# A change to a kernel

A Trainium2 kernel in Tile. Each change is traced through the code before it is run; then its result is given, and at the end why.

## The inputs

From the reference program:

~~~python
kernel_name = 'mk_prb_d1_jaxref_r2_11a9bf'
_drawn_inputs = setup_inputs
def setup_inputs(seed: int=0):
    np.random.seed(seed)
    _w = jnp.asarray
    def _L0_attn_setup():
        import jax, jax.numpy as jnp
        import numpy as np
        B, S, E = (2, 1024, 512)
        H, W_SIZE = (16, 128)
        D = E // H
        key = jax.random.key(seed)
        ks = jax.random.split(key, 7)
        std = 1.0 / np.sqrt(E)
        return {'x': jax.random.normal(ks[0], (B, S, E), dtype=jnp.float32), 'Wq': jax.random.normal(ks[1], (E, E), dtype=jnp.float32) * std, 'bq': jax.random.normal(ks[2], (E,), dtype=jnp.float32) * std, 'Wk': jax.random.normal(ks[3], (E, E), dtype=jnp.float32) * std, 'bk': jax.random.normal(ks[4], (E,), dtype=jnp.float32) * std, 'Wv': jax.random.normal(ks[5], (E, E), dtype=jnp.float32) * std, 'bv': jax.random.normal(ks[6], (E,), dtype=jnp.float32) * std}
    _L0_attn_in = _L0_attn_setup()
    def _L0_ffn_setup():
        import math
        import jax, jax.numpy as jnp
        import numpy as np
        CAPACITY_FACTOR = 1.25
        key = jax.random.key(seed)
        ks = jax.random.split(key, 5)
        B, S, H, F, E = (4, 2048, 512, 512, 32)
        scale_in = 1.0 / math.sqrt(H)
        scale_mid = 1.0 / math.sqrt(F)
        return {'x': jax.random.normal(ks[0], (B, S, H), dtype=jnp.float32), 'w_router': jax.random.normal(ks[1], (H, E), dtype=jnp.float32) * scale_in, 'w_gate': jax.random.normal(ks[2], (E, H, F), dtype=jnp.float32) * scale_in, 'w_up': jax.random.normal(ks[3], (E, H, F), dtype=jnp.float32) * scale_in, 'w_down': jax.random.normal(ks[4], (E, F, H), dtype=jnp.float32) * scale_mid}
    _L0_ffn_in = _L0_ffn_setup()
    _d = {'L0_attn_x': _L0_attn_in['x'], 'L0_attn_Wq': _L0_attn_in['Wq'], 'L0_attn_bq': _L0_attn_in['bq'], 'L0_attn_Wk': _L0_attn_in['Wk'], 'L0_attn_bk': _L0_attn_in['bk'], 'L0_attn_Wv': _L0_attn_in['Wv'], 'L0_attn_bv': _L0_attn_in['bv'], 'L0_ffn_w_router': _L0_ffn_in['w_router'], 'L0_ffn_w_gate': _L0_ffn_in['w_gate'], 'L0_ffn_w_up': _L0_ffn_in['w_up'], 'L0_ffn_w_down': _L0_ffn_in['w_down']}
    _x0 = _d['L0_attn_x']
    _d['L0_attn_x'] = jax.random.normal(jax.random.fold_in(jax.random.key(seed), 1), (8, 1024, 512), dtype=_x0.dtype)
    del _x0
    return _d
def setup_inputs(seed=0):
    import zlib
    import numpy as np
    out = dict(_drawn_inputs(seed))
    spreads = {}
    factors = {'L0_attn_Wq': 2.833, 'L0_attn_bq': 8.0, 'L0_attn_bk': 8.0, 'L0_attn_bv': 8.0}
    for name, (base, spread) in spreads.items():
        noise = np.random.default_rng([zlib.crc32(name.encode()), seed]).standard_normal(out[name].shape)
        drawn = base * np.exp(spread * noise) if base else spread * noise
        out[name] = jnp.asarray(drawn.astype(out[name].dtype))
    for name, factor in factors.items():
        out[name] = (out[name] * factor).astype(out[name].dtype)
    return out
~~~

## The kernel

This version passes the check below.

~~~python
from contextlib import ExitStack
import concourse.bass as bass
import concourse.tile as tile
from concourse import mybir
from concourse.masks import make_identity
from concourse._compat import with_exitstack
F32 = mybir.dt.float32
F32R = mybir.dt.float32r
I32 = mybir.dt.int32
AF = mybir.ActivationFunctionType
ALU = mybir.AluOpType
AX = mybir.AxisListType
PSUM = bass.MemoryType.PSUM
DRAM = bass.MemoryType.DRAM
P = 128
D = 32
LN_EPS = 1e-5
STEP, STEP1 = 5200.0, 7500.0
FAR = float(1 << 22)
@with_exitstack
def kernel_body(
    ctx: ExitStack,
    tc: tile.TileContext,
    x: bass.AP,
    wqkv: list,
    bqk: bass.AP,
    bv: bass.AP,
    w_router: bass.AP,
    w_gate: bass.AP,
    w_up: bass.AP,
    w_down: bass.AP,
    out: bass.AP,
    B: int,
):
    nc = tc.nc
    T, E = x.shape
    S = T // B
    NE = w_router.shape[1]
    FF = w_gate.shape[2]
    NT = S // P
    KC = E // P
    FC = FF // P
    NCK = E // D
    TPB = P // NCK
    U = 512
    NU = T // U
    PU = U // P
    HS = NT // 2
    C = -(-5 * T // (4 * NE))
    QN = -(-C // P)
    QROWS = [min(P, C - q * P) for q in range(QN)]
    ROWS = P * NE * QN
    scale = D ** -0.5
    const = ctx.enter_context(tc.tile_pool(name="const", bufs=1))
    dram = ctx.enter_context(tc.tile_pool(name="dram", bufs=1, space=DRAM))
    xn_d = dram.tile([T, E], F32, name="xn_d")
    tab_d = dram.tile([ROWS, 2], I32, name="tab_d")
    ident = const.tile([P, P], F32, name="ident")
    make_identity(nc, ident)
    ones = const.tile([P, P], F32, name="ones")
    nc.gpsimd.memset(ones, 1.0)
    eps = const.tile([P, 1], F32, name="eps")
    nc.gpsimd.memset(eps, LN_EPS)
    mask = const.tile([P, 3 * P], F32, name="mask")
    nc.gpsimd.memset(mask, 1.0)
    nc.gpsimd.affine_select(
        out=mask[:, 0:P], in_=mask[:, 0:P], pattern=[[1, P]], compare_op=ALU.is_ge,
        fill=0.0, base=0, channel_multiplier=-1,
    )
    nc.gpsimd.affine_select(
        out=mask[:, 2 * P :], in_=mask[:, 2 * P :], pattern=[[-1, P]], compare_op=ALU.is_gt,
        fill=0.0, base=0, channel_multiplier=1,
    )
    tri = mask[:, 0:P]
    eid = const.tile([P, NE], F32, name="eid")
    nc.gpsimd.iota(
        eid, pattern=[[1, NE]], base=-NE, channel_multiplier=0, allow_small_or_imprecise_dtypes=True
    )
    pair = const.tile([P, B * NT, 2], I32, name="pair")
    pair_f = pair.bitcast(F32)
    nc.gpsimd.iota(pair[:, :, 0], pattern=[[P, B * NT]], base=0, channel_multiplier=1)
    row_i = const.tile([P, B * NT], I32, name="row_i")
    count = const.tile([P, NE], F32, name="count")
    nc.gpsimd.memset(count, 0.0)
    far_keys = const.tile([P, HS, 2, 2], F32, name="far_keys")
    nc.gpsimd.memset(far_keys, float(S - 3 * P - 1))
    nc.gpsimd.memset(far_keys[:, 0, :, 0], float(S - 2 * P - 1))
    nc.gpsimd.memset(far_keys[:, HS - 1, :, 1], float(S - 2 * P - 1))
    tab = const.tile([P, NE * QN, 2], I32, name="tab")
    nc.gpsimd.memset(tab, 0)
    nc.gpsimd.iota(tab[:, :, 0], pattern=[[1, NE * QN]], base=T, channel_multiplier=NE * QN)
    tab_rows = tab_d.rearrange("(p r) c -> p r c", p=P)
    def load_raw(pool, w, name):
        t = pool.tile([P, KC, E], F32, tag="raw", name=f"raw_{name}")
        nc.sync.dma_start(out=t, in_=w.rearrange("(k p) f -> p k f", p=P))
        return t
    def split(pool, tag, name, raw):
        hi = pool.tile([P, KC, E], F32R, tag=f"{tag}h", name=f"{name}_h")
        lo = pool.tile([P, KC, E], F32R, tag=f"{tag}l", name=f"{name}_l")
        for h in range(2):
            ks = slice(h * KC // 2, (h + 1) * KC // 2)
            nc.scalar.copy(hi[:, ks], raw[:, ks])
            nc.vector.tensor_sub(lo[:, ks], raw[:, ks], hi[:, ks].bitcast(F32))
        return hi, lo
    with ExitStack() as ph:
        wp = ph.enter_context(tc.tile_pool(name="wqkv", bufs=1))
        xp = ph.enter_context(tc.tile_pool(name="xp", bufs=2))
        xtp = ph.enter_context(tc.tile_pool(name="xtp", bufs=1))
        stg = ph.enter_context(tc.tile_pool(name="stg", bufs=2))
        stk = ph.enter_context(tc.tile_pool(name="stk", bufs=2))
        vp = ph.enter_context(tc.tile_pool(name="vp", bufs=2))
        prob = ph.enter_context(tc.tile_pool(name="prob", bufs=2))
        ptp = ph.enter_context(tc.tile_pool(name="ptp", bufs=1))
        rout = ph.enter_context(tc.tile_pool(name="rout", bufs=1))
        small = ph.enter_context(tc.tile_pool(name="small", bufs=3))
        ps_s = ph.enter_context(tc.tile_pool(name="ps_s", bufs=3, space=PSUM))
        ps_t = ph.enter_context(tc.tile_pool(name="ps_t", bufs=2, space=PSUM))
        ps_o = ph.enter_context(tc.tile_pool(name="ps_o", bufs=1, space=PSUM))
        ps_m = ph.enter_context(tc.tile_pool(name="ps_m", bufs=2, space=PSUM))
        waiting = []
        turn = [0]
        def later(fn, turns):
            waiting.append((turn[0] + turns, fn))
        def tick():
            turn[0] += 1
            for item in [w for w in waiting if w[0] <= turn[0]]:
                waiting.remove(item)
                item[1]()
        mv_of = {}
        def stats(b, tiles):
            if b not in mv_of:
                mv_of[b] = small.tile([P, NT, 2], F32, tag="mv", name=f"mv_{b}", bufs=2)
            for t in tiles:
                xt = xp.tile([P, E], F32, tag="x", name=f"xs_{b}_{t}")
                nc.sync.dma_start(out=xt, in_=x[b * S + t * P : b * S + (t + 1) * P, :])
                yield
                st = small.tile([P, 6], F32, tag="st", name=f"st_{b}_{t}")
                nc.vector.bn_stats(st, xt)
                nc.vector.bn_aggr(mv_of[b][:, t, :], st)
                yield
            ts = slice(tiles[0], tiles[-1] + 1)
            nc.scalar.activation(mv_of[b][:, ts, 1], mv_of[b][:, ts, 1], AF.Sqrt, bias=eps)
            nc.vector.reciprocal(mv_of[b][:, ts, 1], mv_of[b][:, ts, 1])
            yield
        def norm(b, tiles):
            mv = mv_of[b]
            for t in tiles:
                rows = slice(b * S + t * P, b * S + (t + 1) * P)
                xt = xp.tile([P, E], F32, tag="x", name=f"xl_{b}_{t}")
                nc.sync.dma_start(out=xt, in_=x[rows, :])
                yield
                xn = xp.tile([P, E], F32, tag="xn", name=f"xn_{b}_{t}")
                nc.vector.tensor_scalar(
                    xn, xt, mv[:, t, 0:1], mv[:, t, 1:2], ALU.subtract, ALU.mult
                )
                nc.gpsimd.tensor_add(xt, xt, xn)
                yield
                nc.sync.dma_start(out=xn_d[rows, :], in_=xn)
                nc.sync.dma_start(out=out[rows, :], in_=xt)
                yield
        def layer_norm(b, tiles):
            yield from stats(b, tiles)
            yield from norm(b, tiles)
        TR, MM = 109, 216
        w_sb = []
        routes = []
        lg_of = {}
        qk_of, v_of = {}, {}
        def project(u):
            b, n0 = u * U // S, u * U % S // P
            xh = xtp.tile([P, KC, U], F32R, tag="xh", name=f"xh_{u}")
            xl = xtp.tile([P, KC, U], F32R, tag="xl", name=f"xl_{u}")
            def load_xn(t):
                xn = xp.tile([P, E], F32, tag="xr", name=f"xr_{u}_{t}")
                nc.sync.dma_start(out=xn, in_=xn_d[u * U + t * P : u * U + (t + 1) * P, :])
                xns.append(xn)
            xns = []
            for t in range(2):
                load_xn(t)
            yield 0
            for t in range(PU):
                xn = xns[t]
                pt = ps_m.tile([P, KC, P], F32, tag="m", name=f"ptx_{u}_{t}")
                for k in range(KC):
                    nc.tensor.transpose(pt[:, k, :], xn[:, k * P : (k + 1) * P], ident)
                ts = slice(t * P, (t + 1) * P)
                nc.scalar.copy(xh[:, :, ts], pt)
                nc.vector.tensor_sub(xl[:, :, ts], pt, xh[:, :, ts].bitcast(F32))
                if t + 2 < PU:
                    load_xn(t + 2)
                yield KC * TR
            qk_of[u] = []
            for i in range(2):
                qk_d = dram.tile([2, E, U], F32, name=f"qk_{u}_{i}")
                qk_of[u].append(qk_d)
                wh, wl = w_sb[i]
                for cb in range(KC):
                    fs = slice(cb * P, (cb + 1) * P)
                    pm = ps_m.tile([P, U], F32, tag="m", name=f"pm_{u}_{i}_{cb}")
                    for k in range(KC):
                        for j, (l, r) in enumerate(((wh, xh), (wh, xl), (wl, xh))):
                            nc.tensor.matmul(
                                pm, l[:, k, fs], r[:, k, :],
                                start=(k == 0 and j == 0), stop=(k == KC - 1 and j == 2),
                            )
                        if k == KC - 1:
                            st = stg.tile([P, 2, U], F32R, tag="st", name=f"st_{u}_{i}_{cb}")
                            bias = bqk_sb[:, i, cb : cb + 1]
                            nc.scalar.activation(st[:, 0], pm, AF.Identity, bias=bias)
                            nc.vector.scalar_tensor_tensor(
                                st[:, 1], pm, bias, st[:, 0].bitcast(F32), ALU.add, ALU.subtract
                            )
                            later(lambda o=qk_d[:, fs, :].rearrange("h p t -> p h t"), s=st.bitcast(F32):
                                  nc.sync.dma_start(out=o, in_=s), 2)
                        yield 3 * MM
            wh, wl = w_sb[2]
            v_d = dram.tile([U, E], F32, name=f"v_{u}")
            v_of[u] = v_d
            for t in range(PU):
                ts = slice(t * P, (t + 1) * P)
                pm = ps_m.tile([P, E], F32, tag="m", name=f"pv_{u}_{t}")
                for k in range(KC):
                    for j, (l, r) in enumerate(((xh, wh), (xh, wl), (xl, wh))):
                        nc.tensor.matmul(
                            pm, l[:, k, ts], r[:, k, :],
                            start=(k == 0 and j == 0), stop=(k == KC - 1 and j == 2),
                        )
                    if k == KC - 1:
                        vs = stg.tile([P, E], F32, tag="vs", name=f"vs_{u}_{t}", bufs=1)
                        nc.vector.tensor_tensor(vs, pm, bv_sb, ALU.add)
                        later(lambda o=v_d[ts, :], s=vs: nc.sync.dma_start(out=o, in_=s), 2)
                    yield 3 * MM
            if b not in lg_of:
                lg_of[b] = rout.tile([P, NT, NE], F32, tag="lg", name=f"lg_{b}", bufs=2)
            pl = ps_m.tile([2 * NE, U], F32, tag="m", name=f"pl_{u}")
            for k in range(KC):
                for j, r in enumerate((xh, xl)):
                    nc.tensor.matmul(
                        pl, wr_sb[:, k, :], r[:, k, :],
                        start=(k == 0 and j == 0), stop=(k == KC - 1 and j == 1),
                    )
                if k % 2:
                    yield 4 * MM
            lt = stg.tile([2 * NE, U], F32, tag="vs", name=f"lt_{u}", bufs=1)
            nc.scalar.copy(lt, pl)
            yield 0
            pg = ps_m.tile([P, PU, 2, NE], F32, tag="m", name=f"pg_{u}")
            for t in range(PU):
                nc.tensor.transpose(
                    pg[:, t].rearrange("p h e -> p (h e)"), lt[:, t * P : (t + 1) * P],
                    ident[: 2 * NE, : 2 * NE],
                )
            lg = lg_of[b][:, n0 : n0 + PU, :]
            nc.scalar.copy(lg, pg[:, :, 1, :])
            nc.vector.tensor_tensor(lg, lg, pg[:, :, 0, :], ALU.add)
            yield PU * TR
            if n0 + PU == NT:
                routes.append(route(b))
        def route(b):
            lg = lg_of.pop(b)
            def wide(v):
                return v.unsqueeze(2).to_broadcast([P, NT, NE])
            red = small.tile([P, NT], F32, tag="red", name=f"red_{b}")
            nc.vector.tensor_reduce(red, lg, AX.X, ALU.max)
            pr = rout.tile([P, NT, NE], F32, tag="pr", name=f"pr_{b}")
            nc.vector.tensor_tensor(pr, lg, wide(red), ALU.subtract)
            yield
            nc.scalar.activation(pr, pr, AF.Exp)
            yield
            nc.vector.tensor_reduce(red, pr, AX.X, ALU.add)
            nc.vector.reciprocal(red, red)
            nc.vector.tensor_tensor(pr, pr, wide(red), ALU.mult)
            gate = small.tile([P, NT], F32, tag="gate", name=f"gate_{b}")
            nc.vector.tensor_reduce(gate, pr, AX.X, ALU.max)
            cols = slice(b * NT, (b + 1) * NT)
            nc.gpsimd.tensor_copy(pair_f[:, cols, 1], gate)
            hot = rout.tile([P, NT, NE], F32, tag="hot", name=f"hot_{b}")
            eids = eid.unsqueeze(1).to_broadcast([P, NT, NE])
            nc.vector.tensor_tensor(hot, pr, wide(gate), ALU.is_equal)
            yield
            nc.vector.tensor_tensor(hot, hot, eids, ALU.mult)
            top = small.tile([P, NT], F32, tag="top", name=f"top_{b}")
            nc.vector.tensor_reduce(top, hot, AX.X, ALU.min)
            nc.vector.tensor_tensor(hot, eids, wide(top), ALU.is_equal)
            yield
            before = rout.tile([P, NT, NE], F32, tag="before", name=f"before_{b}")
            nc.gpsimd.tensor_copy(before[:, 0, :], count)
            for t in range(1, NT):
                nc.gpsimd.tensor_add(before[:, t, :], before[:, t - 1, :], hot[:, t - 1, :])
            nc.gpsimd.tensor_add(count, before[:, NT - 1, :], hot[:, NT - 1, :])
            yield
            yield
            ps = ps_m.tile([P, NT, NE], F32, tag="m", name=f"pos_{b}")
            psf = ps.rearrange("p t e -> p (t e)")
            nc.tensor.matmul(psf, tri, hot.rearrange("p t e -> p (t e)"), start=True, stop=False)
            nc.tensor.matmul(psf, ones, before.rearrange("p t e -> p (t e)"), start=False, stop=True)
            nc.vector.tensor_tensor(hot, hot, ps, ALU.mult)
            pos = small.tile([P, NT], F32, tag="pos", name=f"pos_{b}")
            nc.vector.tensor_reduce(pos, hot, AX.X, ALU.add)
            yield
            nq = NE * QN
            row = small.tile([P, NT], F32, tag="row", name=f"row_{b}")
            nc.vector.tensor_scalar(row, top, float(QN), float(NE * QN - nq), ALU.mult, ALU.add)
            nc.vector.scalar_tensor_tensor(row, pos, float(nq), row, ALU.mult, ALU.add)
            far = small.tile([P, NT], F32, tag="far", name=f"far_{b}")
            for q in range(1, QN):
                nc.vector.tensor_scalar(
                    far, pos, q * P + 0.5, float(1 - P * nq), ALU.is_gt, ALU.mult
                )
                nc.vector.tensor_add(row, row, far)
            nc.vector.tensor_scalar(far, pos, C + 0.5, FAR, ALU.is_gt, ALU.mult)
            nc.vector.tensor_add(row, row, far)
            nc.vector.tensor_copy(row_i[:, cols], row)
            yield
            for t in range(b * NT, (b + 1) * NT):
                nc.gpsimd.indirect_dma_start(
                    out=tab_d[:, :],
                    out_offset=bass.IndirectOffsetOnAxis(ap=row_i[:, t : t + 1], axis=0),
                    in_=pair[:, t, :],
                    in_offset=None,
                    bounds_check=ROWS - 1,
                    oob_is_err=False,
                )
                yield
        class Pair:
            pass
        def g_of(s, g):
            h, t = g // 2, g % 2 * HS + s
            return h, t, max(t - 1, 0), min(t + 2, NT)
        def fetch(n):
            u, t = n // PU, n % PU
            pr = Pair()
            pr.n = n
            pr.raw = []
            for i, parts in enumerate(((0, 0, 1), (0, 1, 0))):
                raw = stk.tile([3 * D, NCK, P], F32, tag="raw", name=f"raw_{n}_{i}")
                src = qk_of[u][i][:, :, t * P : (t + 1) * P].rearrange("h (c d) t -> h d c t", d=D)
                for s, part in enumerate(parts):
                    nc.sync.dma_start(out=raw[s * D : (s + 1) * D], in_=src[part])
                pr.raw.append(raw)
            pr.v = vp.tile([P, 2 * NT, D], F32, tag="v", name=f"v_{n}", bufs=3)
            nc.sync.dma_start(
                out=pr.v,
                in_=v_of[u][t * P : (t + 1) * P, :].rearrange(
                    "(hb ti) (c d) -> (ti c) hb d", ti=TPB, d=D
                ),
            )
            return pr
        def relay(pr, piece):
            i, h = piece % 2, piece // 2
            if h == 0:
                o = stk.tile([3 * D, 2 * NT, P], F32R, tag=f"qk{i}", name=f"qk_{pr.n}_{i}")
                pr.qk.append(o)
            src = pr.raw[i].rearrange("p c (hb ti) -> p hb ti c", ti=TPB)
            dst = pr.qk[i].rearrange("p hb (ti c) -> p hb ti c", ti=TPB)
            hs = slice(h * NT, (h + 1) * NT)
            nc.vector.tensor_copy(dst[:, hs], src[:, hs])
        def far_values(pr):
            v4 = pr.v.rearrange("p (h t) d -> p t h d", h=2)
            rest = vp.tile([P, HS, 2, 2, D], F32, tag="rest", name=f"rest_{pr.n}", bufs=1)
            def r(t):
                return rest[:, t % HS, :, t // HS, :]
            add = nc.gpsimd.tensor_add
            nc.gpsimd.tensor_copy(r(NT - 3), v4[:, NT - 1])
            for t in range(NT - 4, -1, -1):
                add(r(t), r(t + 1), v4[:, t + 2])
            nc.gpsimd.tensor_copy(r(NT - 2), v4[:, 0])
            for t in range(2, NT - 2):
                add(r(t), r(t), r(NT - 2))
                add(r(NT - 2), r(NT - 2), v4[:, t - 1])
            add(r(NT - 1), r(NT - 2), v4[:, NT - 3])
            pr.rest = rest
        def far_sums(pr):
            ps = ps_m.tile([P, HS * 4 * D], F32, tag="m", name=f"psr_{pr.n}")
            nc.tensor.matmul(
                ps, ones, pr.rest.rearrange("p s h f d -> p (s h f d)"), start=True, stop=True
            )
            pr.rs = vp.tile([P, HS * 4, D], F32, tag="rs", name=f"rs_{pr.n}")
            nc.scalar.copy(pr.rs, ps.rearrange("p (a d) -> p a d", d=D))
        W3 = 3 * P
        def scores(pr, s, g):
            h, t, j0, j1 = g_of(s, g)
            w = (j1 - j0) * P
            if g == 0:
                pr.p[s] = prob.tile([P, 4, W3 + 1], F32, tag="p", name=f"p_{pr.n}_{s}", bufs=3)
                nc.gpsimd.memset(pr.p[s][:, :, W3 : W3 + 1], 0.0)
                pr.mx[s] = small.tile([P, 4], F32, tag="mx", name=f"mx_{pr.n}_{s}")
            ps = ps_s.tile([P, W3], F32, tag="s", name=f"s_{pr.n}_{s}_{g}")
            nc.tensor.matmul(
                ps[:, :w], pr.qk[0][:, h * NT + t, :], pr.qk[1][:, h * NT + j0 : h * NT + j1, :],
                start=True, stop=True,
            )
            m0 = (j0 - t + 1) * P
            nc.vector.tensor_tensor_reduce(
                pr.p[s][:, g, W3 - w : W3], ps[:, :w], mask[:, m0 : m0 + w],
                scale=scale, scalar=0.0, op0=ALU.mult, op1=ALU.max,
                accum_out=pr.mx[s][:, g : g + 1],
            )
            if g == 3:
                nm = small.tile([P, 4], F32, tag="nm", name=f"nm_{pr.n}_{s}")
                nc.vector.tensor_scalar_mul(nm, pr.mx[s], -1.0)
                pr.nm[s] = nm
        def exps(pr, s, g):
            _, _, j0, j1 = g_of(s, g)
            w = (j1 - j0) * P
            pg = pr.p[s][:, g, W3 - w : W3 + 1]
            nc.scalar.activation(
                pg, pg, AF.Exp, bias=pr.nm[s][:, g : g + 1], accum_out=pr.den[:, s * 4 + g : s * 4 + g + 1]
            )
            if g == 3:
                nc.gpsimd.tensor_copy(pr.em[:, s * 4 : s * 4 + 4], pr.p[s][:, :, W3])
        PTN = [2, 3, 3, 2, 1]
        def roles(s):
            yield -1, (s - 1 if s else HS), (2 if s > 1 else s), (range(4) if s else (1, 3))
            yield 0, s, (0, 1, 1, 1)[s], range(4)
            yield 1, s + 1, 0, (range(4) if s < HS - 1 else (0, 2))
        def transposed(pr, s, r):
            dj, k, place, gs = list(roles(s))[r]
            if pr.pT is None:
                pr.pT = [
                    ptp.tile([P, 4, n * P], F32, tag=f"pT{i}", name=f"pT_{pr.n}_{i}")
                    for i, n in enumerate(PTN)
                ]
            pt = ps_t.tile([P, 4, P], F32, tag="t", name=f"t_{pr.n}_{s}_{r}")
            for g in gs:
                _, t, j0, j1 = g_of(s, g)
                c = W3 - (j1 - t - dj) * P
                nc.tensor.transpose(pt[:, g, :], pr.p[s][:, g, c : c + P], ident)
            g0, gd = gs[0], gs[1] - gs[0]
            o = pr.pT[k][:, g0::gd, place * P : (place + 1) * P]
            if r == 1:
                nc.vector.tensor_copy(o, pt[:, g0::gd, :])
            else:
                nc.scalar.copy(o, pt[:, g0::gd, :])
        def values(pr, k):
            if pr.o is None:
                pr.o = ps_o.tile([P, HS * P], F32, tag="o", name=f"o_{pr.n}")
            n = PTN[k]
            for g in range(4):
                h, half = g // 2, g % 2
                j = k + half * HS if k < HS else HS - half
                q0 = max(k - 1, 0) if k < HS else (HS - 1) * (1 - half)
                nc.tensor.matmul(
                    pr.o[g * D : (g + 1) * D, q0 * P : (q0 + n) * P],
                    pr.v[:, h * NT + j, :], pr.pT[k][:, g, :],
                    start=(k == 0), stop=(k == HS), skip_group_check=True,
                    tile_position=(0, g * D),
                )
        def finish_a(pr):
            pr.oT = vp.tile([P, HS * P], F32, tag="oT", name=f"oT_{pr.n}", bufs=1)
            nc.scalar.copy(pr.oT, pr.o)
            den = pr.den
            ef = small.tile([P, HS * 4], F32, tag="ef", name=f"ef_{pr.n}")
            nc.gpsimd.tensor_tensor(ef, pr.em, far_keys.rearrange("p s h f -> p (s h f)"), ALU.mult)
            nc.gpsimd.tensor_add(den, den, ef)
            pr.rd = small.tile([P, HS * 4], F32, tag="rd", name=f"rd_{pr.n}")
            nc.vector.reciprocal(pr.rd, den)
            wide = [P, HS * 4, D]
            nc.gpsimd.tensor_tensor(pr.rs, pr.rs, pr.em.unsqueeze(2).to_broadcast(wide), ALU.mult)
        def finish_b(pr):
            ps = ps_m.tile([P, HS * 4, D], F32, tag="m", name=f"av_{pr.n}")
            for s in range(HS):
                nc.tensor.transpose(
                    ps[:, s * 4 : s * 4 + 4, :].rearrange("p g d -> p (g d)"),
                    pr.oT[:, s * P : (s + 1) * P], ident,
                )
            wide = [P, HS * 4, D]
            nc.vector.tensor_tensor(pr.rs, ps, pr.rs, ALU.add)
            nc.gpsimd.tensor_tensor(pr.rs, pr.rs, pr.rd.unsqueeze(2).to_broadcast(wide), ALU.mult)
            o = pr.rs.rearrange("p (a f) d -> p a f d", f=2)
            bs = pr.base.rearrange("p (f s) (h d) -> p f (s h) d", f=2, d=D)
            for f in range(2):
                nc.gpsimd.tensor_add(bs[:, f], bs[:, f], o[:, :, f, :])
            later(lambda o=pr.rows, s=pr.base: nc.sync.dma_start(out=o, in_=s), 6)
        def load_base(pr):
            n = pr.n
            b, hp = n // NT, n % NT
            pr.rows = out[b * S : (b + 1) * S, hp * 2 * D : (hp + 1) * 2 * D].rearrange(
                "(t p) d -> p t d", p=P
            )
            pr.base = vp.tile([P, NT, 2 * D], F32, tag="base", name=f"base_{n}", bufs=2)
            nc.sync.dma_start(out=pr.base, in_=pr.rows)
        first = layer_norm(0, range(PU))
        for _ in range(5):
            next(first)
        raws = []
        for i, w in enumerate(wqkv[:2]):
            raws.append(load_raw(stk, w, i))
        for _ in first:
            pass
        bqk_sb = const.tile([P, 2, KC], F32, name="bqk_sb")
        nc.sync.dma_start(out=bqk_sb, in_=bqk)
        bv_sb = const.tile([P, E], F32, name="bv_sb")
        nc.sync.dma_start(out=bv_sb, in_=bv.unsqueeze(0).to_broadcast([P, E]))
        wr_raw = rout.tile([P, KC, NE], F32, tag="pr", name="wr_raw")
        nc.sync.dma_start(out=wr_raw, in_=w_router.rearrange("(k p) e -> p k e", p=P))
        nc.sync.dma_start(out=tab_rows, in_=tab)
        for i in range(2):
            w_sb.append(split(wp, f"w{i}", f"w{i}", raws[i]))
        w_sb.append(split(wp, "w2", "w2", load_raw(stk, wqkv[2], 2)))
        wr_sb = const.tile([P, KC, 2 * NE], F32R, name="wr_sb")
        nc.vector.tensor_copy(wr_sb[:, :, :NE], wr_raw)
        nc.vector.tensor_sub(wr_sb[:, :, NE:], wr_raw, wr_sb[:, :, :NE].bitcast(F32))
        rest_ln = layer_norm(0, range(PU, NT))
        for _ in project(0):
            tick()
            next(rest_ln, None)
        for _ in rest_ln:
            tick()
        for _ in range(4):
            tick()
        NPR = NU * PU
        steps = [(n, s) for n in range(NPR) for s in range(HS)]
        pairs = {}
        done = [0]
        def projects():
            for u in range(1, NU):
                while normed[0] < (u + 1) * U // P:
                    next(norms)
                yield from project(u)
                done[0] = u
        def all_norms():
            for b in range(1, B):
                for _ in stats(b, range(NT)):
                    yield
                for t in range(NT):
                    yield from norm(b, [t])
                    normed[0] += 1
        normed = [NT]
        norms = all_norms()
        fill = projects()
        clock = [0.0, 0.0]
        def work(ns):
            clock[0] += ns
        def pace(ns):
            clock[1] += ns
            while clock[0] < clock[1]:
                ns = next(fill, None)
                if ns is None:
                    clock[0] = clock[1]
                else:
                    clock[0] += ns
                tick()
        def begin(n):
            if n < NPR:
                while done[0] < n // PU:
                    clock[0] += next(fill)
                    tick()
                    if done[0] == n // PU:
                        for _ in range(4):
                            tick()
                pr = pairs[n] = fetch(n)
                pr.p, pr.mx, pr.nm = {}, {}, {}
                pr.pT = pr.o = None
                pr.qk = []
                pr.den = small.tile([P, HS * 4], F32, tag="den", name=f"den_{n}")
                pr.em = small.tile([P, HS * 4], F32, tag="em", name=f"em_{n}")
        def relays(n, pieces):
            if n < NPR:
                for i in pieces:
                    relay(pairs[n], i)
        def at(i):
            return pairs[steps[i][0]], steps[i][1]
        def scores_at(i, gs):
            if i < len(steps):
                for g in gs:
                    scores(*at(i), g)
                    work(163)
        def exps_at(i, gs):
            if i < len(steps):
                for g in gs:
                    exps(*at(i), g)
        ordered = ctx.enter_context(ExitStack())
        ordered.enter_context(tc.manual_schedule())
        last = len(steps) - 1
        def values_at(i):
            for lag, sv, ks in ((1, 3, (2, 4)), (2, 3, (3,)), (1, 1, (0,)), (1, 2, (1,))):
                if 0 <= i - lag <= last and steps[i - lag][1] == sv:
                    pv, _ = at(i - lag)
                    for k in ks:
                        values(pv, k)
                        work(PTN[k] * 260)
                    if ks == (3,):
                        finish_a(pv)
        begin(0)
        relays(0, range(4))
        begin(1)
        relays(1, range(1))
        for i in range(2):
            scores_at(i, range(4))
        exps_at(0, range(4))
        for i in range(len(steps) + 5):
            n, s = steps[min(i, last)]
            live = i <= last
            quarter = STEP / 4 if i > 10 else STEP1 / 4
            if live:
                if s == 0:
                    relays(n + 1, (1,))
                    far_values(pairs[n])
                if s == 1:
                    relays(n + 1, (2, 3))
                    far_sums(pairs[n])
                    work(860)
                if s == 2:
                    begin(n + 2)
                    load_base(pairs[n])
                if s == 3:
                    relays(n + 2, (0,))
                for _ in range(1 if i > 10 else 4):
                    next(norms, None)
                if s % 2 and routes:
                    if next(routes[0], 0) == 0:
                        routes.pop(0)
                scores_at(i + 2, (0, 1))
                pace(quarter)
                values_at(i)
                pr, _ = at(i)
                transposed(pr, s, 0)
                work(4 * TR)
                exps_at(i + 1, (0, 1))
                scores_at(i + 2, (2,))
                pace(quarter)
                transposed(pr, s, 1)
                work(4 * TR)
                scores_at(i + 2, (3,))
                if i % 3 == 0:
                    next(norms, None)
                pace(quarter)
                transposed(pr, s, 2)
                work(4 * TR)
                exps_at(i + 1, (2, 3))
            if live:
                pace(quarter)
            else:
                values_at(i)
                tick()
            if 0 <= i - 3 <= last and steps[i - 3][1] == HS - 1:
                finish_b(pairs.pop(steps[i - 3][0]))
                work(4 * TR)
        for r in routes:
            for _ in r:
                tick()
        for _ in range(8):
            tick()
        ordered.close()
    with ExitStack() as ph:
        wsp = ph.enter_context(tc.tile_pool(name="wsp", bufs=2))
        gat = ph.enter_context(tc.tile_pool(name="gat", bufs=2))
        act = ph.enter_context(tc.tile_pool(name="act", bufs=2))
        ps_x = ph.enter_context(tc.tile_pool(name="ps_x", bufs=2, space=PSUM))
        ps_h = ph.enter_context(tc.tile_pool(name="ps_h", bufs=2, space=PSUM))
        ps_y = ph.enter_context(tc.tile_pool(name="ps_y", bufs=2, space=PSUM))
        slots = act.tile([P, NE * QN, 2], I32, tag="slots", name="slots", bufs=1)
        nc.sync.dma_start(out=slots, in_=tab_rows)
        gates = slots.bitcast(F32)
        near = act.tile([P, NE * QN], I32, tag="near", name="near", bufs=1)
        nc.vector.tensor_scalar_min(near, slots[:, :, 0], float(T - 1))
        def gather(e):
            tiles = []
            for name, src in (("xg", xn_d), ("bs", out)):
                t = gat.tile([P, QN, E], F32, tag=name, name=f"{name}_{e}")
                for q, n in enumerate(QROWS):
                    s = e * QN + q
                    nc.gpsimd.indirect_dma_start(
                        out=t[:n, q, :],
                        out_offset=None,
                        in_=src[:, :],
                        in_offset=bass.IndirectOffsetOnAxis(ap=near[:n, s : s + 1], axis=0),
                        bounds_check=T - 1,
                        oob_is_err=False,
                    )
                tiles.append(t)
            return tiles
        def inputs(e, xg):
            xh = act.tile([P, KC, C], F32R, tag="xh", name=f"exh_{e}")
            xl = act.tile([P, KC, C], F32R, tag="xl", name=f"exl_{e}")
            for k in range(KC):
                pt = ps_x.tile([P, C], F32, tag="x", name=f"px_{e}_{k}")
                for q, n in enumerate(QROWS):
                    nc.tensor.transpose(
                        pt[:, q * P : q * P + n], xg[:n, q, k * P : (k + 1) * P], ident[:n, :n]
                    )
                nc.scalar.copy(xh[:, k, :], pt)
                nc.vector.tensor_sub(xl[:, k, :], pt, xh[:, k, :].bitcast(F32))
            return xh, xl
        srcs = [(e, i) for e in range(NE) for i in range(3)]
        ws = (w_gate, w_up, w_down)
        raw_of, w_of = {}, {}
        def load_w(m):
            if m < len(srcs):
                e, i = srcs[m]
                raw_of[m] = load_raw(wsp, ws[i][e], f"e{e}_{i}")
        def split_w(m):
            if m < len(srcs):
                e, i = srcs[m]
                w_of[m] = split(wsp, f"ew{i}", f"ew{e}_{i}", raw_of.pop(m))
        got = {0: gather(0)}
        for m in range(3):
            load_w(m)
            split_w(m)
        load_w(3)
        load_w(4)
        xT = {0: inputs(0, got[0][0])}
        got[1] = gather(1)
        for e in range(NE):
            xh, xl = xT.pop(e)
            bs = got.pop(e)[1]
            wg, wu, wd = (w_of.pop(e * 3 + i) for i in range(3))
            hh = act.tile([P, FC, C], F32R, tag="hh", name=f"hh_{e}")
            hl = act.tile([P, FC, C], F32R, tag="hl", name=f"hl_{e}")
            for f in range(FC):
                fs = slice(f * P, (f + 1) * P)
                pgu = []
                for name, (wh, wl) in (("g", wg), ("u", wu)):
                    ps = ps_h.tile([P, C], F32, tag=name, name=f"p{name}_{e}_{f}")
                    for k in range(KC):
                        for j, (l, r) in enumerate(((wh, xh), (wh, xl), (wl, xh))):
                            nc.tensor.matmul(
                                ps, l[:, k, fs], r[:, k, :],
                                start=(k == 0 and j == 0), stop=(k == KC - 1 and j == 2),
                            )
                    pgu.append(ps)
                sg = act.tile([P, C], F32, tag="sg", name=f"sg_{e}_{f}")
                nc.scalar.activation(sg, pgu[0], AF.Silu)
                nc.vector.tensor_tensor(sg, pgu[1], sg, ALU.mult)
                nc.scalar.copy(hh[:, f, :], sg)
                nc.vector.tensor_sub(hl[:, f, :], sg, hh[:, f, :].bitcast(F32))
                if f < 3:
                    m = e * 3 + 3 + f
                    split_w(m)
                    load_w(m + 2)
            if e + 1 < NE:
                xT[e + 1] = inputs(e + 1, got[e + 1][0])
            for q, n in enumerate(QROWS):
                s = e * QN + q
                py = ps_y.tile([P, E], F32, tag="y", name=f"py_{e}_{q}")
                for f in range(FC):
                    for j, (l, r) in enumerate(((hh, wd[0]), (hh, wd[1]), (hl, wd[0]))):
                        nc.tensor.matmul(
                            py[:n, :], l[:, f, q * P : q * P + n], r[:, f, :],
                            start=(f == 0 and j == 0), stop=(f == FC - 1 and j == 2),
                        )
                yo = act.tile([P, E], F32, tag="yo", name=f"yo_{e}_{q}", bufs=QN)
                nc.vector.scalar_tensor_tensor(
                    yo[:n, :], py[:n, :], gates[:n, s, 1:2], bs[:n, q, :], ALU.mult, ALU.add
                )
                nc.gpsimd.indirect_dma_start(
                    out=out[:, :],
                    out_offset=bass.IndirectOffsetOnAxis(ap=slots[:n, s, 0:1], axis=0),
                    in_=yo[:n, :],
                    in_offset=None,
                    bounds_check=T - 1,
                    oob_is_err=False,
                )
            if e + 2 < NE:
                got[e + 2] = gather(e + 2)
def kernel(**inputs):
    import numpy as np
    import concourse.bacc as bacc
    from concourse.bass_utils import run_bass_kernel_spmd
    def given(name):
        return np.asarray(inputs["L0_" + name])
    def by_chunk(v):
        return v.reshape(-1, P).T
    x = given("attn_x")
    B, S, E = x.shape
    arrays = {
        "x": x.reshape(B * S, E),
        "wq": given("attn_Wq").T,
        "wk": given("attn_Wk").T,
        "wv": given("attn_Wv").T,
        "bqk": np.stack([by_chunk(given(f"attn_b{n}")) for n in "qk"], axis=1),
        "bv": given("attn_bv"),
        "w_router": given("ffn_w_router"),
        "w_gate": given("ffn_w_gate"),
        "w_up": given("ffn_w_up"),
        "w_down": given("ffn_w_down"),
    }
    arrays = {f"in_{n}_dram": np.ascontiguousarray(a) for n, a in arrays.items()}
    nc = bacc.Bacc("TRN2", target_bir_lowering=False, num_devices=1)
    args = [
        nc.dram_tensor(n, a.shape, mybir.dt.from_np(a.dtype), kind="ExternalInput").ap()
        for n, a in arrays.items()
    ]
    out = nc.dram_tensor("out_0_dram", (B * S, E), F32, kind="ExternalOutput").ap()
    with tile.TileContext(nc) as tc:
        kernel_body(
            tc, args[0], args[1:4], *args[4:], out, B
        )
    r = run_bass_kernel_spmd(nc, [arrays], core_ids=[0])
    return r.results[0]["out_0_dram"].reshape(B, S, E)
~~~

## The check

Each version is built for the chip and then run in the instruction-level simulator with its race detector on. The run must end, and the outputs must be finite and agree with the reference within bounds. A version can fail by a data race, a semaphore race, a deadlock, NaN or inf, wrong values, a read of memory that it has not written, or a refusal by the build. The simulator fills memory that was never written with NaN and refuses most reads of bytes that still belong to an earlier tile. Tile gives a tile its slot at its first write; tiles of one tag take their slots in the order in which the code first writes them, while other ready work may be reordered; a deadlock over slots is found when the kernel is built. The race detector takes semaphore waits and drains, with what follows from them, as order. Queue order serves between TensorE's matmuls and transposes, except in the row-tile case below; on another engine it does not order a compute instruction's write after an earlier compute instruction's read, whatever the distance. It also counts as data races, when nothing orders them, two engines on one PSUM bank and 32-partition quadrant, reads included; two matmuls from different row tiles of one tiling mode into one bank and quadrant; and two Pool instructions in which different Q7 cores both read or both write the same 16 partitions, the cores being counted from each operand's start partition. A wait on an engine's compute instruction covers its earlier compute instructions. Most reads of SBUF or PSUM bytes last written under another tensor's name are refused, padding included.

## Change 1, to the kernel above

~~~diff
--- before.py
+++ after.py
@@ -83,9 +83,9 @@
     count = const.tile([P, NE], F32, name="count")
     nc.gpsimd.memset(count, 0.0)
     far_keys = const.tile([P, HS, 2, 2], F32, name="far_keys")
-    nc.gpsimd.memset(far_keys, float(S - 3 * P - 1))
-    nc.gpsimd.memset(far_keys[:, 0, :, 0], float(S - 2 * P - 1))
-    nc.gpsimd.memset(far_keys[:, HS - 1, :, 1], float(S - 2 * P - 1))
+    nc.gpsimd.memset(far_keys, float(S - 3 * P))
+    nc.gpsimd.memset(far_keys[:, 0, :, 0], float(S - 2 * P))
+    nc.gpsimd.memset(far_keys[:, HS - 1, :, 1], float(S - 2 * P))
     tab = const.tile([P, NE * QN, 2], I32, name="tab")
     nc.gpsimd.memset(tab, 0)
     nc.gpsimd.iota(tab[:, :, 0], pattern=[[1, NE * QN]], base=T, channel_multiplier=NE * QN)
@@ -184,11 +184,24 @@
                 for k in range(KC):
                     nc.tensor.transpose(pt[:, k, :], xn[:, k * P : (k + 1) * P], ident)
                 ts = slice(t * P, (t + 1) * P)
-                nc.scalar.copy(xh[:, :, ts], pt)
+                nc.vector.tensor_copy(xh[:, :, ts], pt)
                 nc.vector.tensor_sub(xl[:, :, ts], pt, xh[:, :, ts].bitcast(F32))
                 if t + 2 < PU:
                     load_xn(t + 2)
-                yield KC * TR
+                yield 3 * MM * 2
+            if b not in lg_of:
+                lg_of[b] = rout.tile([P, NT, NE], F32, tag="lg", name=f"lg_{b}", bufs=2)
+            pl = ps_m.tile([2 * NE, U], F32, tag="m", name=f"pl_{u}")
+            for k in range(KC):
+                for j, r in enumerate((xh, xl)):
+                    nc.tensor.matmul(
+                        pl, wr_sb[:, k, :], r[:, k, :],
+                        start=(k == 0 and j == 0), stop=(k == KC - 1 and j == 1),
+                    )
+                if k % 2:
+                    yield 4 * MM
+            lt = stg.tile([2 * NE, U], F32, tag="vs", name=f"lt_{u}", bufs=1)
+            nc.scalar.copy(lt, pl)
             qk_of[u] = []
             for i in range(2):
                 qk_d = dram.tile([2, E, U], F32, name=f"qk_{u}_{i}")
@@ -206,13 +219,23 @@
                         if k == KC - 1:
                             st = stg.tile([P, 2, U], F32R, tag="st", name=f"st_{u}_{i}_{cb}")
                             bias = bqk_sb[:, i, cb : cb + 1]
-                            nc.scalar.activation(st[:, 0], pm, AF.Identity, bias=bias)
+                            nc.vector.tensor_scalar_add(st[:, 0], pm, bias)
                             nc.vector.scalar_tensor_tensor(
                                 st[:, 1], pm, bias, st[:, 0].bitcast(F32), ALU.add, ALU.subtract
                             )
                             later(lambda o=qk_d[:, fs, :].rearrange("h p t -> p h t"), s=st.bitcast(F32):
                                   nc.sync.dma_start(out=o, in_=s), 2)
                         yield 3 * MM
+            pg = ps_m.tile([P, PU, 2, NE], F32, tag="m", name=f"pg_{u}")
+            for t in range(PU):
+                nc.tensor.transpose(
+                    pg[:, t].rearrange("p h e -> p (h e)"), lt[:, t * P : (t + 1) * P],
+                    ident[: 2 * NE, : 2 * NE],
+                )
+            lg = lg_of[b][:, n0 : n0 + PU, :]
+            nc.scalar.copy(lg, pg[:, :, 1, :])
+            nc.vector.tensor_tensor(lg, lg, pg[:, :, 0, :], ALU.add)
+            yield 3 * MM
             wh, wl = w_sb[2]
             v_d = dram.tile([U, E], F32, name=f"v_{u}")
             v_of[u] = v_d
@@ -230,30 +253,6 @@
                         nc.vector.tensor_tensor(vs, pm, bv_sb, ALU.add)
                         later(lambda o=v_d[ts, :], s=vs: nc.sync.dma_start(out=o, in_=s), 2)
                     yield 3 * MM
-            if b not in lg_of:
-                lg_of[b] = rout.tile([P, NT, NE], F32, tag="lg", name=f"lg_{b}", bufs=2)
-            pl = ps_m.tile([2 * NE, U], F32, tag="m", name=f"pl_{u}")
-            for k in range(KC):
-                for j, r in enumerate((xh, xl)):
-                    nc.tensor.matmul(
-                        pl, wr_sb[:, k, :], r[:, k, :],
-                        start=(k == 0 and j == 0), stop=(k == KC - 1 and j == 1),
-                    )
-                if k % 2:
-                    yield 4 * MM
-            lt = stg.tile([2 * NE, U], F32, tag="vs", name=f"lt_{u}", bufs=1)
-            nc.scalar.copy(lt, pl)
-            yield 0
-            pg = ps_m.tile([P, PU, 2, NE], F32, tag="m", name=f"pg_{u}")
-            for t in range(PU):
-                nc.tensor.transpose(
-                    pg[:, t].rearrange("p h e -> p (h e)"), lt[:, t * P : (t + 1) * P],
-                    ident[: 2 * NE, : 2 * NE],
-                )
-            lg = lg_of[b][:, n0 : n0 + PU, :]
-            nc.scalar.copy(lg, pg[:, :, 1, :])
-            nc.vector.tensor_tensor(lg, lg, pg[:, :, 0, :], ALU.add)
-            yield PU * TR
             if n0 + PU == NT:
                 routes.append(route(b))
         def route(b):
@@ -382,8 +381,7 @@
             h, t, j0, j1 = g_of(s, g)
             w = (j1 - j0) * P
             if g == 0:
-                pr.p[s] = prob.tile([P, 4, W3 + 1], F32, tag="p", name=f"p_{pr.n}_{s}", bufs=3)
-                nc.gpsimd.memset(pr.p[s][:, :, W3 : W3 + 1], 0.0)
+                pr.p[s] = prob.tile([P, 4, W3], F32, tag="p", name=f"p_{pr.n}_{s}", bufs=3)
                 pr.mx[s] = small.tile([P, 4], F32, tag="mx", name=f"mx_{pr.n}_{s}")
             ps = ps_s.tile([P, W3], F32, tag="s", name=f"s_{pr.n}_{s}_{g}")
             nc.tensor.matmul(
@@ -397,18 +395,13 @@
                 accum_out=pr.mx[s][:, g : g + 1],
             )
             if g == 3:
-                nm = small.tile([P, 4], F32, tag="nm", name=f"nm_{pr.n}_{s}")
-                nc.vector.tensor_scalar_mul(nm, pr.mx[s], -1.0)
-                pr.nm[s] = nm
+                nc.vector.tensor_scalar_mul(pr.nm[:, s * 4 : s * 4 + 4], pr.mx[s], -1.0)
         def exps(pr, s, g):
             _, _, j0, j1 = g_of(s, g)
             w = (j1 - j0) * P
-            pg = pr.p[s][:, g, W3 - w : W3 + 1]
-            nc.scalar.activation(
-                pg, pg, AF.Exp, bias=pr.nm[s][:, g : g + 1], accum_out=pr.den[:, s * 4 + g : s * 4 + g + 1]
-            )
-            if g == 3:
-                nc.gpsimd.tensor_copy(pr.em[:, s * 4 : s * 4 + 4], pr.p[s][:, :, W3])
+            pg = pr.p[s][:, g, W3 - w : W3]
+            c = slice(s * 4 + g, s * 4 + g + 1)
+            nc.scalar.activation(pg, pg, AF.Exp, bias=pr.nm[:, c], accum_out=pr.den[:, c])
         PTN = [2, 3, 3, 2, 1]
         def roles(s):
             yield -1, (s - 1 if s else HS), (2 if s > 1 else s), (range(4) if s else (1, 3))
@@ -428,10 +421,7 @@
                 nc.tensor.transpose(pt[:, g, :], pr.p[s][:, g, c : c + P], ident)
             g0, gd = gs[0], gs[1] - gs[0]
             o = pr.pT[k][:, g0::gd, place * P : (place + 1) * P]
-            if r == 1:
-                nc.vector.tensor_copy(o, pt[:, g0::gd, :])
-            else:
-                nc.scalar.copy(o, pt[:, g0::gd, :])
+            nc.scalar.copy(o, pt[:, g0::gd, :])
         def values(pr, k):
             if pr.o is None:
                 pr.o = ps_o.tile([P, HS * P], F32, tag="o", name=f"o_{pr.n}")
@@ -449,6 +439,7 @@
         def finish_a(pr):
             pr.oT = vp.tile([P, HS * P], F32, tag="oT", name=f"oT_{pr.n}", bufs=1)
             nc.scalar.copy(pr.oT, pr.o)
+            nc.scalar.activation(pr.em, pr.nm, AF.Exp)
             den = pr.den
             ef = small.tile([P, HS * 4], F32, tag="ef", name=f"ef_{pr.n}")
             nc.gpsimd.tensor_tensor(ef, pr.em, far_keys.rearrange("p s h f -> p (s h f)"), ALU.mult)
@@ -544,16 +535,17 @@
         def begin(n):
             if n < NPR:
                 while done[0] < n // PU:
-                    clock[0] += next(fill)
+                    clock[0] += next(fill, 0)
                     tick()
                     if done[0] == n // PU:
                         for _ in range(4):
                             tick()
                 pr = pairs[n] = fetch(n)
-                pr.p, pr.mx, pr.nm = {}, {}, {}
+                pr.p, pr.mx = {}, {}
                 pr.pT = pr.o = None
                 pr.qk = []
                 pr.den = small.tile([P, HS * 4], F32, tag="den", name=f"den_{n}")
+                pr.nm = small.tile([P, HS * 4], F32, tag="nm", name=f"nm_{n}")
                 pr.em = small.tile([P, HS * 4], F32, tag="em", name=f"em_{n}")
         def relays(n, pieces):
             if n < NPR:
@@ -580,6 +572,9 @@
                     for k in ks:
                         values(pv, k)
                         work(PTN[k] * 260)
+                    if ks == (2, 4):
+                        far_sums(pv)
+                        work(860)
                     if ks == (3,):
                         finish_a(pv)
         begin(0)
@@ -596,14 +591,12 @@
             if live:
                 if s == 0:
                     relays(n + 1, (1,))
-                    far_values(pairs[n])
                 if s == 1:
                     relays(n + 1, (2, 3))
-                    far_sums(pairs[n])
-                    work(860)
                 if s == 2:
                     begin(n + 2)
                     load_base(pairs[n])
+                    far_values(pairs[n])
                 if s == 3:
                     relays(n + 2, (0,))
                 for _ in range(1 if i > 10 else 4):
~~~

### Trace

1. The diff, hunk by hunk.
- `far_keys` constants rise by 1, to 640 and 768.
- `xh` copy out of `pt` moves to VectorE; its yield goes from 436 to 1296.
- The router matmuls (`pl`, tag "m") and the `lt` copy (stg tag "vs", bufs=1) move ahead of Q/K; `yield 0` goes.
- `st[:, 0]` is written by VectorE `tensor_scalar_add`.
- The `pg` transposes (tag "m") and `lg` move between Q/K and V.
- `p` loses column W3 and its memset; `nm` becomes one [P,16] tile per pair (small, bufs=3); `em` comes from one Exp in `finish_a`.
- All `pT` copies go to ScalarE.
- `next(fill, 0)`; `far_sums` moves into `values_at`; `far_values` moves to s == 2.

2. Sizes: S=1024, NT=8, HS=4, PU=4, NU=16, NPR=64, 256 steps. Does the denominator still match? Before, the extra zero column added exp(-mx) through `accum_out`, so the total was (639+1)·em or (767+1)·em. Now `pg = pr.p[s][:, g, W3 - w : W3]` omits it and `far_keys` holds 640 or 768. These equal 1024−384 and 1024−256. `em = Exp(nm)` with nm = −mx is the old column value. Column order `s * 4 + g` matches `far_keys` "p (s h f)". The sums agree.

3. Is any unwritten `p` byte read? For w=256, columns 128..383 are written. In `transposed`, `c = W3 - (j1 - t - dj) * P`. For t=0 (j1=2), dj=0 gives c=128, dj=1 gives 256, and dj=−1 is limited to g in (1,3). For t=7 (j1=8), dj=−1 gives 128 and dj=0 gives 256. All lie in the written range. The old reader of column W3 is removed with it.

4. Legality of new operands. `nc.vector.tensor_copy(xh[:, :, ts], pt)` writes F32R from VectorE, as `wr_sb` and `relay` outputs are written; its single tensor input is in PSUM. `tensor_scalar_add(st[:, 0], pm, bias)` has one PSUM tensor and an SBUF pointer scalar. The Trainium skill, "PSUM — Partial Sum Buffer", allows one PSUM tensor input on VectorE and does not count pointer scalars. The next VectorE op reads `st[:, 0]` and `xh` on the same engine; these are tile accesses outside any critical section, so Tile puts the wait in. With a single `op0` add, the result rounds into F32R and the second op takes the remainder.

5. Tag "vs", bufs=1, is the delicate place. `vs_u_3` is written at k=3, then `later(..., 2)` delays its DMA by two ticks. Its slot is freed only after that DMA. Is `lt_{u+1}` written before it? After the write comes `yield 3 * MM` (tick 1); project u+1 gives `yield 0` (tick 2, the DMA is traced), four transposes yields and two router yields before `nc.scalar.copy(lt, pl)`. The DMA is already traced. In between, `next(norms)` may trace sync DMAs that depend on nothing in "vs". Within V, `vs_t+1` comes four yields after `vs_t`, beyond the two-tick delay.

6. `lt` now lives through Q/K. Its readers, the `pg` transposes, precede `vs_u_0`'s write by four yields, so the slot is released by earlier-traced work. Q/K staging uses tag "st", not "vs". No later-traced instruction holds this slot.

7. Tag "m", two slots. `pl` is open across yields at k=1 and k=3, and the `lt` copy follows the k=3 yield. In those gaps the main loop may trace `psr`, `av` or `pos`; each is written and read within one call (`far_sums`, `finish_b`, the unyielded part of `route`). One slot is held by `pl`, and the other cycles with readers traced before the next writer. `pg` is written and read before its yield. Each tile takes its own bank, and on `pg` ScalarE then VectorE are ordered through `lg`.

8. Did removing the tail yields endanger `v_d` before `fetch`? Old code had four yields after the last V write; new code has one. For u=0: `for _ in range(4): tick()` follows. For u≥1 through `pace`: `done[0] = u` is set inside the `next(fill)` that follows the last yield, and `pace` ticks right after, whether it gets 0 or None. That is tick 2, so the DMA of `vs_u_3` is traced in the same loop pass. Through `begin`: `next(fill, 0)`, `tick()`, then four more. For u=15, generator exhaustion returns 0 rather than raising, with `done[0]` = 15. In each route the write of `v_d` is traced before `fetch` reads it. The Q/K stores fire sixteen yields earlier.

9. `nm` slots. Pair n's `nm` is first written at `scores_at(i + 2, (3,))` with i = 4n−2 (in the prologue for n=0). Its last reader is `finish_a`, lag 2 after step 4n+3, so i = 4n+5. Pair n+3 first writes at i = 4n+10; for n=0 that is 10 against 5, for n=60 it is 250 against 245. Three slots suffice. All 16 columns are written by i = 4n+1, before the Exp at 4n+5. `em` is written and consumed in `finish_a` alone.

10. `far_values` at i = 4n+2 writes `rest` (bufs=1); `far_sums` runs at lag 1 after s=3, i = 4n+4. The next `rest` write is at 4n+6, after that reader. `pr.v` (bufs=3) is last read at 4n+5; `v_{n+3}` is fetched by `begin(n + 2)` of pair n+1 at 4n+6. `rs` (bufs=2) is written at 4n+4, read in `finish_a` at 4n+5 and `finish_b` at 4n+6; `rs_{n+2}` comes at 4n+12. For n=63: i=256 runs the `else` branch, `values_at(256)` has i−1=255 with s=3, so `far_sums` is traced; `finish_a` at 257, `finish_b` at 258, inside range(261). `pairs.pop` at 4n+6 comes after each `at()` lookup.

11. Routing and `lg`. `lg` (bufs=2) is written slightly earlier. `wr_sb` is written before `project(0)` is driven. The larger yield raises a project's claimed time from about 36,000 to about 40,000, against about 83,000 of `pace` per four pairs less roughly 40,000 of `work`; projects stay near step or are pulled by `begin`. A route needs about 16 calls at two per pair, eight pairs, and `lg_b` is read only in its first segment, well before `lg_{b+2}` four projects on. Remaining routes are drained by `for r in routes`.

12. Space and neighbours. `p` shrinks; `nm` grows to 64 bytes a slot. PSUM tags are unchanged: 3+2+1+2 = 8 banks. The removed Pool memset and strided copy carried no order that others need. The reordered Pool adds use full 128-partition operands starting at partition 0, so each core keeps its own partitions.

13. Weighing. The arithmetic is equivalent (step 2), and each slot is released by earlier-traced readers (5–7, 9, 10). The riskiest new access is `fetch` reading `v_d` with one yield left after the last V write; the `tick()` directly after `next(fill...)` in `pace` and `begin` closes it. The residual risk is a slot cycle in the manually ordered interleave, of which none was found. The forecast is a pass.

Verdict before the run: it passes the check (chance of passing: 82 in 100).

### Result

The version deadlocked.

~~~text
DeadlockException: Deadlock detected!
Tile psr_6_3027 (needed by I-3028, InstMatmult from kernel.py::374) is waiting for a slot of tag 'm' of pool 'ps_m' (bufs=2); all of that tag's slots are held by pm_3_0_1_2951, pm_3_0_2_3014.
Tile base_6_2843 (needed by I-2844, InstDMACopy from kernel.py::473) is waiting for a slot of tag 'base' of pool 'vp' (bufs=2); all of that tag's slots are held by base_4_2217, base_5_2529.
If the tiles on a line above must be live at the same time, raise bufs= for their tag or give some of them another tag.
  line 779, in kernel: with tile.TileContext(nc) as tc:
~~~

## Trying a fix

The message has base_6's load waiting on base_4 and base_5, and psr_6 waiting on pm_3_0_1 and pm_3_0_2. `finish_b` of pair 4 ends step 22 and defers base_4's store six ticks; base_6 loads at step 26. Steps 23 to 25 pace 15600; work is 9516 (transposes 3924, scores 1956, values 2340, far_sums 860, finish_b 436), leaving 6084. The change's `yield 3 * MM * 2` claims 1296 per tick, so project 3's start gives too few ticks and the store follows the load. Later sync DMAs block, likely a norm load, then VectorE's readers of pm_3_0_1. A project claims 38664 against 35216 per four pairs, so `begin` would overrun too. Restoring 436 cures both; a shorter store delay would leave the overrun.

~~~diff
--- before.py
+++ after.py
@@ -189,5 +189,5 @@
                 if t + 2 < PU:
                     load_xn(t + 2)
-                yield 3 * MM * 2
+                yield KC * TR
             if b not in lg_of:
                 lg_of[b] = rout.tile([P, NT, NE], F32, tag="lg", name=f"lg_{b}", bufs=2)
~~~

A project now claims 35224, eight above the room per four pairs, and the early STEP1 lead covers that. The three-step window then gives at least about seven ticks, even across the two 864 router yields and a carried overshoot, so each base store is traced before the load that reuses its slot. No space or bank count changes. The remaining risk is a second fault in the moved router, `far_sums` or `nm` code that the deadlock hid; a pass is likelier. Chance of passing: 84 in 100.

The patched version passed the check.

The pass bears out the larger yield as the trigger, though the patched version was not run on a chip. It cures the fault by restoring the ticks, and gives up only the larger claimed time of the `xh` stage. The likely norm load stays unproven. The six-tick `later(...)` in `finish_b` still has no guard and could be mended too.

## Why change 1 failed

The deciding rule comes from the code and the message: a slot frees only after its tile's last access, here the deferred store, and under `tc.manual_schedule()` a store traced behind the waiting load on one queue cannot free it. Before the change, yields of at most 864 gave seven or more ticks in that window; the failing version gave five by hand count, one short of six.

On a chip. The build stops while the instructions are being ordered, so no program exists and nothing reaches a chip.

The trace in hindsight. No step visited tag "base". Step 10 followed `rest`, `pr.v` and `rs` but not `pr.base`, whose releasing store is delayed six ticks. Step 13's "each slot is released by earlier-traced readers" was therefore unchecked, and it was false for `base`.

Step 11 read the larger yield only as pacing: "projects stay near step or are pulled by `begin`". The printed `pace` ticks once per yield consumed, so a larger yield means fewer ticks. Dividing the time left between `finish_b` at 4n+6 and `load_base` at 4n+10 by the new yields would have shown six ticks at risk.

Step 11's numbers were also off: a project claimed 35,012 before and 38,664 after, and `work` per four pairs is 47,984, not "roughly 40,000". In step 8 the old code had five yields after the last V write, not four. Step 7 did not consider that an "m" reader could stall behind a blocked sync queue, the likely source of the `psr_6` line. The pass of the patched version agrees with the trace's verdict on the other hunks as they stand together, but tests none of them alone.

To carry over. When a change alters the costs that pace a hand-interleaved trace, list every deferred store that releases a pool slot. Count the fewest ticks between its deferral and the load on the same queue that reuses its slot; they must reach the delay.
